# A change to a kernel

A Trainium2 kernel in raw Bass. Each change is traced through the code before it is run; then its result is given, and at the end why.

## The inputs

From the reference program:

~~~python
kernel_name = 'mk_xattn_ffn_d1_seqx_r2_bac3b0'
~~~

The reference program's inputs, by name, type and shape:

~~~text
x: float32 [8, 512, 512]
ctx_1024: float32 [8, 512, 512]
L0_xattn_W_proj: float32 [512, 512]
L0_xattn_b_proj: float32 [512]
L0_ffn_wf: float32 [512, 512]
L0_ffn_uf: float32 [512, 512]
L0_ffn_bf: float32 [512]
L0_ffn_wi: float32 [512, 512]
L0_ffn_ui: float32 [512, 512]
L0_ffn_bi: float32 [512]
L0_ffn_wc: float32 [512, 512]
L0_ffn_uc: float32 [512, 512]
L0_ffn_bc: float32 [512]
L0_ffn_wo: float32 [512, 512]
L0_ffn_uo: float32 [512, 512]
L0_ffn_bo: float32 [512]
L0_ffn_in_c: float32 [512]
~~~

## The kernel

This version passes the check below. Parts that the changes do not touch are left out, as marked.

~~~python
from contextlib import ExitStack
import concourse.bass as bass
from concourse import mybir
F32 = mybir.dt.float32
F32R = mybir.dt.float32r
ALU = mybir.AluOpType
ACT = mybir.ActivationFunctionType
P = 128
HEAD = 32
HPG = P // HEAD
WINDOW = 64
KEYS = P + 2 * WINDOW
EPS = 1e-5
NEG = -3.0e38
DMA = 16
def bass_xattn_ffn(nc, x, ctx_rows, ctx_t, w_proj, b_proj, w_gates, u_gates, biases, w_out, u_out, b_out, in_c,
                   out, x1_dram, x2t_dram):
    B, T, D = x.shape
    TT = T // P
    G = D // P
    SCALE = float(HEAD) ** -0.5
    NG = 3
    UNITS = NG * G
    TILES = B * TT
    SLOTS = TILES * G
    ALL_UNITS = B * UNITS
    KSTEPS = 2 * G
    KEY0 = [max(P * t - WINDOW, 0) for t in range(TT)]
    SEEN = [min(P * (t + 1) + WINDOW, T) - KEY0[t] for t in range(TT)]
    MASK0 = [WINDOW + KEY0[t] - (P * t - WINDOW) for t in range(TT)]
    MASKW = KEYS + 2 * WINDOW
    FIRST_CELL = G * TT + 3
    OWN_BANKS = FIRST_CELL + 1
    XR = 4
    PAIR = 2
    chunks = [(gt, u, k) for gt in range(NG) for u in range(2) for k in range(0, G, PAIR)]
    NCH = len(chunks)
    cell_order = [(u, k) for u in range(2) for k in range(G)]
# ... lines 39 to 41 left out
    state_read = max(j for j, (_, part) in enumerate(cell_order) if part >= G)
    first_of = {u: min(j for j, (v, _) in enumerate(cell_order) if v == u) for u in range(UNITS)}
    last_of = {u: max(j for j, (v, _) in enumerate(cell_order) if v == u) for u in range(UNITS)}
    products = [(b, j) for b in range(B) for j in range(len(cell_order))]
    PER_SLOT = len(cell_order) // (TT * G)
    def v_loads(i):
        return 1 if SEEN[i % TT] == KEYS else 2
    steps = []
    cells_done = 0
    gates_due = []
    def cells(n):
        nonlocal cells_done
        for b, j in products[cells_done:cells_done + n]:
            u, _ = cell_order[j]
            steps.append(("cell", (b, j)))
            if j == last_of[u]:
                steps.append(("gate", UNITS * b + u))
                gates_due.append(("blend", UNITS * b + u))
                if u == UNITS - 1:
                    gates_due.append(("state", G * b + G - 1))
            if j == state_read:
                gates_due.extend(("state", G * b + m) for m in range(G - 1))
        cells_done += min(n, len(products) - cells_done)
    def gates():
        while gates_due:
            steps.append(gates_due.pop(0))
    def tile_steps(kind, i):
        if 0 <= i < TILES:
            steps.append((kind, i))
    steps += [("load_x", 0), ("load_k", 0), ("load_x", 1), ("load_v", 0), ("load_x", 2)]
    steps += [("load_k", 1), ("load_v", 1)]
    steps += [("ln1", 0), ("ln1b", 0), ("bias", 0), ("query", 0), ("ln1", 1)]
    steps += [("score", 0), ("score", 1), ("exp", 0), ("recip", 0)]
    split_slots = [1 + 3 * c // 2 for c in range(NCH)]
    n = 0
    while cells_done < len(products):
        i, s = n // G, n % G
        if n + 1 in split_slots:
            steps.append(("load_w", split_slots.index(n + 1)))
        early = n <= FIRST_CELL
        if s == 0 and n > FIRST_CELL + 1:
            tile_steps("mult", i - 1)
        if s == 1 and early:
            tile_steps("resid", i - 1)
        if n < SLOTS:
            steps.append(("turn", n))
        if early:
            steps.append(("exp", n + 1))
        else:
            cells(2)
        if n + 2 < SLOTS:
            steps.append(("score", n + 2))
        if early:
            tile_steps(("proj", "query", "turn2", "spread")[s], (i - 1, i + 1, i - 1, i)[s])
        elif n + 1 < SLOTS:
            steps.append(("exp", n + 1))
        if n < SLOTS:
            steps.append(("value", n))
        gates()
        if n + 1 < SLOTS:
            steps.append(("recip", n + 1))
        if s == 0:
            tile_steps("ln1b", i + 1)
            tile_steps("bias", i + 1)
            if not early:
                tile_steps("proj", i - 1)
                tile_steps("resid", i - 1)
            tile_steps("load_k", i + 2)
            tile_steps("load_v", i + 1) if i > 0 else None
        if s == 1:
            tile_steps("stat2", i - 1)
# ... lines 113 to 120 left out
        if s == 3:
            if early:
                tile_steps("mult", i)
            else:
                tile_steps("spread", i)
        if n in split_slots:
            steps.append(("split", split_slots.index(n)))
        if n < G:
            steps.append(("state_low", n))
        if n >= FIRST_CELL:
            cells(PER_SLOT - 2)
# ... lines 132 to 135 left out
    RING = 8
# ... lines 137 to 143 left out
    H_RING = 6
    with ExitStack() as ctx:
        def sb(name, shape, dt):
            return ctx.enter_context(nc.sbuf_tensor(name, shape, dt))
        def pb(name):
            return ctx.enter_context(nc.psum_tensor(name, [P, 512], F32))
        def sem(name):
            return ctx.enter_context(nc.semaphore(name))
        gate_w = sb("gate_w", [P, NG, 2, 2, G, D], F32R)
        state = sb("state", [P, G, T], F32)
        with nc.sbuf_tensor("early_w", [P, 2 * G, D], F32) as early_w:
            raw_w = [early_w[:, k:k + PAIR, :] for k in range(0, 2 * G, PAIR)]
        RAW = len(raw_w)
# ... lines 157 to 163 left out
        xn = sb("xn", [P, D], F32)
        x2 = sb("x2", [P, D], F32)
        queries = sb("queries", [P, 2, G, P], F32)
        keys = sb("keys", [P, 2, G, KEYS], F32)
        values = sb("values", [P, 2, 2, D], F32)
        probs = sb("probs", [P, 2, HPG, KEYS], F32)
        probs_t = sb("probs_t", [P, 2 * HPG, P], F32)
        recip = sb("recip", [P, G, P], F32)
        attn = sb("attn", [P, G, P], F32)
        gate = sb("gate", [P, 2, T], F32)
        mask = sb("mask", [P, MASKW], F32)
        ident = sb("ident", [P, P], F32)
        bp_row = sb("bp_row", [P, D], F32)
        rowmin = sb("rowmin", [P, 2, HPG], F32)
        rowsum = sb("rowsum", [P, 2, G, HPG], F32)
        invsum = sb("invsum", [P, 2, G, HPG], F32)
        bias = sb("bias", [P, NG, G], F32)
        c0 = sb("c0", [P, G], F32)
# ... lines 182 to 190 left out
        rs2 = sb("rs2", [P, 2], F32)
        ps_a = [pb(f"ps_a{h}") for h in range(HPG)]
        ps_v = pb("ps_v")
        ps_m = pb("ps_m")
        ps_g = [pb("ps_g0"), pb("ps_g1")]
        x_in = [sem(f"x_in{r}") for r in range(XR)]
        k_in = [sem("k_in0"), sem("k_in1")]
        v_in = [sem("v_in0"), sem("v_in1")]
        w_in = [sem(f"w_in{c}") for c in range(NCH)]
        c_in = sem("c_in"); const_in = sem("const_in"); bp_in = sem("bp_in"); wp_in = sem("wp_in")
        x1_out = [sem(f"x1_out{r}") for r in range(XR)]
        x2t_out = [sem("x2t_out0"), sem("x2t_out1")]
        raw_in = sem("raw_in"); bo_in = sem("bo_in")
        x2t_in = {b: sem(f"x2t_in{b}") for b in range(B - 2)}
        x1_in = [sem(f"x1_in{r}") for r in range(X1_RING)]
        stored = [sem(f"stored{r}") for r in range(H_RING)]
        consts = sem("consts"); rstd1 = sem("rstd1"); rstd2 = sem("rstd2"); xr_ready = sem("xr_ready")
        inv = sem("inv"); w_lo = sem("w_lo"); summed = sem("summed")
        stat1 = sem("stat1"); aggr1 = sem("aggr1"); var1 = sem("var1"); ln1 = sem("ln1")
        masked = sem("masked"); inverted = sem("inverted"); turned_b = sem("turned_b")
        attn_t = sem("attn_t"); x1_done = sem("x1_done")
        stat2 = sem("stat2"); aggr2 = sem("aggr2"); var2 = sem("var2"); x2_done = sem("x2_done"); x2_lo = sem("x2_lo")
        in_gate = sem("in_gate"); kept = sem("kept"); cell = sem("cell"); c_lo = sem("c_lo")
        bias_half = sem("bias_half"); c_set = sem("c_set"); ps_set = sem("ps_set"); c2_set = sem("c2_set")
        out_lo = sem("out_lo"); emptied_ps = sem("emptied_ps"); last_summed = sem("last_summed")
        q_ready = sem("q_ready"); expd = sem("expd"); turned_a = sem("turned_a"); recip_out = sem("recip_out")
        x2_hi = sem("x2_hi"); w_hi = sem("w_hi"); gated = sem("gated"); c_hi = sem("c_hi"); c_init = sem("c_init")
        out_hi = sem("out_hi"); tanhed = sem("tanhed")
        q_turned = sem("q_turned"); scored = sem("scored"); turned = sem("turned"); valued = sem("valued")
        spread = sem("spread"); projected = sem("projected"); state_used = sem("state_used")
        x2_turned = sem("x2_turned"); gate_sum = sem("gate_sum")
        out_sum = sem("out_sum")
        raw_wo = keys[:, :, :, :].rearrange("p a g k -> p (a g k)").rearrange("p (k n) -> p k n", n=D)
        raw_uo = values[:, :, :, :].rearrange("p a c n -> p (a c) n")
        wo_hi, wo_lo = gate_w[:, 0, 0, 0], gate_w[:, 0, 0, 1]
        uo_hi, uo_lo = gate_w[:, 0, 1, 0], gate_w[:, 0, 1, 1]
        base = state
        probs_rows = probs[:, :, :, :].rearrange("p a h k -> p (a h k)").rearrange("p (r n) -> p r n", n=D)
        x1_ring = [probs_rows[:, r, :] for r in range(4)]
        x1_ring += [raw_wo[:, k, :] for k in range(G)] + [raw_uo[:, k, :] for k in range(G)]
        h_ring = [probs_t[:, HPG * r:HPG * (r + 1), :].rearrange("p a q -> p (a q)") for r in range(2)]
        h_ring += [xr[:, r, :] for r in range(XR)]
        x2t_home = {B - 1: x2t[(B - 1) % 2], B - 2: x2t[B % 2]}
        for r, b in enumerate(range(B - 3, 1, -1)):
            x2t_home[b] = gate_w[:, 1 + r // 2, r % 2]
        x2t_home[1] = x2t_home[B - 1]
        x2t_home[0] = x2t_home[B - 2]
        ps_turn = [ps_g if n < OWN_BANKS else ps_a for n in range(SLOTS)]
        ps_ring = ps_a + [ps_v, ps_m] + ps_g
        block = ctx.enter_context(nc.Block())
        def need(eng, s, n):
            if n > 0:
                eng.wait_ge(s, n)
        @block.sync
        def _(sp):
# ... lines 246 to 249 left out
            def load_x1(first, last):
                for o in range(first, last):
                    b, t = outs[o]
                    sp.dma_start(x1_ring[o % X1_RING], x1_rows[TT * b + t]).then_inc(x1_in[o % X1_RING], DMA)
            for kind, i in steps:
                b, t = (i // TT, i % TT) if isinstance(i, int) else (0, 0)
                if kind == "load_x":
                    need(sp, x1_out[i % XR], DMA * (i // XR))
                    need(sp, x2_done, i - XR + 1)
                    sp.dma_start(xr[:, i % XR, :], x_rows[i]).then_inc(x_in[i % XR], DMA)
                if kind == "load_k":
                    need(sp, scored, G * (i - 1))
                    sp.dma_start(keys[:, i % 2, :, 0:SEEN[t]], k_cols[b, :, :, KEY0[t]:KEY0[t] + SEEN[t]])\
                      .then_inc(k_in[i % 2], DMA)
                if kind == "load_v":
                    need(sp, valued, G * (i - 1))
                    rows = ctx_rows[b, KEY0[t]:KEY0[t] + SEEN[t], :]
                    if v_loads(i) == 1:
                        sp.dma_start(values[:, i % 2], rows.rearrange("(c p) n -> p c n", p=P)).then_inc(v_in[i % 2], DMA)
                    else:
                        sp.dma_start(values[:, i % 2, 0], rows[0:P, :]).then_inc(v_in[i % 2], DMA)
                        sp.dma_start(values[0:SEEN[t] - P, i % 2, 1], rows[P:SEEN[t], :]).then_inc(v_in[i % 2], DMA)
                    if i == 1:
                        sp.dma_start(wp[:, :, :], w_proj.rearrange("(k p) n -> p k n", p=P)).then_inc(wp_in, DMA)
                if kind == "load_w":
                    gt, u, k = chunks[i]
                    rows = (u_gates if u else w_gates)[gt][k * P:(k + PAIR) * P, :]
                    need(sp, w_lo, PAIR * (i - RAW + 1))
                    sp.dma_start(raw_w[i % RAW], rows.rearrange("(k p) n -> p k n", p=P)).then_inc(w_in[i], DMA)
                if kind == "ln2b":
                    sp.wait_ge(x1_done, i + 1)
# ... lines 281 to 285 left out
                if kind == "load_out":
                    sp.wait_ge(scored, SLOTS)
                    sp.wait_ge(valued, SLOTS)
                    sp.dma_start(raw_wo, w_out.rearrange("(k p) n -> p k n", p=P)).then_inc(raw_in, DMA)
                    sp.dma_start(raw_uo, u_out.rearrange("(k p) n -> p k n", p=P)).then_inc(raw_in, DMA)
                    sp.wait_ge(xr_ready, TILES)
                    sp.dma_start(bp_row[:, :], b_out.partition_broadcast(P)).then_inc(bo_in, DMA)
                    sp.wait_ge(turned, 2 * SLOTS)
                    for r in range(XR):
                        sp.wait_ge(x1_out[r], DMA * (TILES // XR))
                    load_x1(0, 4)
            def reload(b):
                for part in range(2):
                    sp.dma_start(x2t_home[b][:, part].bitcast(F32), x2t_dram[b, :, part]).then_inc(x2t_in[b], DMA)
# ... lines 300 to 329 left out
        def _(pool):
            pool.memset(ident[:, :], 0.0).then_inc(consts, 1)
            pool.memset(mask[:, :], 0.0).then_inc(consts, 1)
            pool.memset(half[:, :], -0.5).then_inc(consts, 1)
            pool.wait_ge(consts, 3)
            pool.affine_select(out=ident[:, :], in_=ident[:, :], compare_op=ALU.not_equal, fill=1.0,
                               base=0, pattern=[[-1, P]], channel_multiplier=1).then_inc(consts, 1)
            pool.affine_select(out=mask[:, :], in_=mask[:, :], compare_op=ALU.is_ge, fill=NEG,
                               base=-WINDOW, pattern=[[1, MASKW]], channel_multiplier=-1).then_inc(consts, 1)
            pool.wait_ge(consts, 5)
            pool.affine_select(out=mask[:, :], in_=mask[:, :], compare_op=ALU.is_ge, fill=NEG,
                               base=3 * WINDOW, pattern=[[-1, MASKW]], channel_multiplier=1).then_inc(consts, 1)
            for kind, i in steps:
                if kind == "ln1":
                    pool.wait_ge(var1, i + 1)
                    pool.tensor_tensor(rs1[:, i % 2:i % 2 + 1], ve1[:, i % 2:i % 2 + 1], half[:, :], ALU.pow)\
                        .then_inc(rstd1, 1)
                if kind == "bias":
                    pool.wait_ge(ln1, i + 1)
                    if i == 0:
                        pool.wait_ge(bp_in, DMA)
                    pool.tensor_tensor(xr[:, i % XR, :], xr[:, i % XR, :], bp_row[:, :], ALU.add).then_inc(xr_ready, 1)
                if kind == "split":
                    gt, u, k0 = chunks[i]
                    for k in range(k0, k0 + PAIR):
                        pool.wait_ge(w_hi, PAIR * i + k - k0 + 1)
                        pool.tensor_tensor(gate_w[:, gt, u, 1, k, :], raw_w[i % RAW][:, k - k0, :],
                                           gate_w[:, gt, u, 0, k, :].bitcast(F32), ALU.subtract).then_inc(w_lo, 1)
                if kind == "recip":
                    pool.wait_ge(inverted, i + 1)
                    need(pool, spread, i // G)
                    pool.tensor_copy(recip[:, i % G, :].rearrange("p (h d) -> p h d", h=HPG),
                                     invsum[:, i // G % 2, i % G, :].unsqueeze(2).to_broadcast([P, HPG, HEAD]))\
                        .then_inc(inv, 1)
                if kind == "stat2":
                    pool.wait_ge(var2, i + 1)
                    pool.tensor_tensor(rs2[:, i % 2:i % 2 + 1], ve2[:, i % 2:i % 2 + 1], half[:, :], ALU.pow)\
                        .then_inc(rstd2, 1)
            for o in range(len(outs) - 1):
                pool.wait_ge(tanhed, o + 1)
                pool.wait_ge(x1_in[o % X1_RING], DMA * (o // X1_RING + 1))
                row = h_ring[o % H_RING]
                pool.tensor_tensor(row, row, x1_ring[o % X1_RING], ALU.add).then_inc(summed, 1)
        @block.tensor
        def _(pe):
            def product(ps, lhs, rhs, start, stop):
                pe.matmul(ps, lhs[0], rhs[0], start=start, stop=False)
                pe.matmul(ps, lhs[0], rhs[1], start=False, stop=False)
                return pe.matmul(ps, lhs[1], rhs[0], start=False, stop=stop)
            pe.wait_ge(consts, 4)
            for kind, i in steps:
                if kind == "query":
                    pe.wait_ge(ln1, i + 1)
                    need(pe, q_ready, i)
                    need(pe, x1_done, i - 1)
                    for g in range(G):
                        mm = pe.transpose(ps_m[:, g * P:(g + 1) * P], xn[:, g * P:(g + 1) * P], ident[:, :])
                    mm.then_inc(q_turned, 1)
                if kind == "score":
                    tile, g = i // G, i % G
                    if g == 0:
                        pe.wait_ge(k_in[tile % 2], DMA * (tile // 2 + 1))
                        pe.wait_ge(q_ready, tile + 1)
                    need(pe, masked, HPG * i)
                    if i - 2 >= OWN_BANKS:
                        pe.wait_ge(turned_a, i - 1)
                        pe.wait_ge(turned_b, i - 1)
                    seen = SEEN[tile % TT]
                    for h in range(HPG):
                        rows = slice(HEAD * h, HEAD * (h + 1))
                        mm = pe.matmul(ps_a[h][:, 0:seen], queries[rows, tile % 2, g, :], keys[rows, tile % 2, g, 0:seen],
                                       start=True, stop=True)
                    mm.then_inc(scored, 1)
                if kind == "turn":
                    if i >= OWN_BANKS:
                        pe.wait_ge(masked, HPG * min(i + 2, SLOTS))
                    else:
                        if i == 0:
                            pe.wait_ge(ps_set, 2)
                        need(pe, turned_a, i)
                        need(pe, turned_b, i)
                    for h in range(HPG):
                        pe.wait_ge(expd, HPG * i + h + 1)
                        for c in range(2):
                            at_ = ((h % 2) * 2 + c) * P
                            some = min(SEEN[i // G % TT] - c * P, P)
                            mm = pe.transpose(ps_turn[i][h // 2][0:some, at_:at_ + P],
                                              probs[:, i % 2, h, c * P:c * P + some], ident[:, :])
                        if h % 2 == 1:
                            mm.then_inc(turned, 1)
                if kind == "value":
                    tile, g = i // G, i % G
                    pe.wait_ge(turned_a, i + 1)
                    pe.wait_ge(turned_b, i + 1)
                    if g == 0:
                        pe.wait_ge(v_in[tile % 2], DMA * sum(v_loads(j) for j in range(tile % 2, tile + 1, 2)))
                        need(pe, attn_t, tile)
                    for c in range(2):
                        some = min(SEEN[tile % TT] - c * P, P)
                        for h in range(HPG):
                            mm = pe.matmul(ps_v[HEAD * h:HEAD * (h + 1), g * P:(g + 1) * P],
                                           values[0:some, tile % 2, c, g * P + HEAD * h:g * P + HEAD * (h + 1)],
                                           probs_t[0:some, 2 * h + c, :], start=(c == 0), stop=(c == 1))
                    mm.then_inc(valued, 1)
                if kind == "spread":
                    pe.wait_ge(inv, G * (i + 1))
                    need(pe, q_ready, min(i + 2, TILES))
                    need(pe, x2_lo, i)
                    for g in range(G):
                        mm = pe.transpose(ps_m[:, g * P:(g + 1) * P], recip[:, g, :], ident[:, :])
                    mm.then_inc(spread, 1)
                if kind == "proj":
                    if i == 0:
                        pe.wait_ge(wp_in, DMA)
                    pe.wait_ge(attn_t, i + 1)
                    for k in range(G):
                        mm = pe.matmul(ps_m[:, :], attn[:, k, :], wp[:, k, :], start=(k == 0), stop=(k == G - 1))
                    mm.then_inc(projected, 1)
                if kind == "turn2":
                    pe.wait_ge(x2_done, i + 1)
                    need(pe, q_ready, min(i + 3, TILES))
                    for k in range(G):
                        mm = pe.transpose(ps_m[:, k * P:(k + 1) * P], x2[:, k * P:(k + 1) * P], ident[:, :])
                    mm.then_inc(x2_turned, 1)
                if kind == "cell":
                    b, j = i
                    u, part = cell_order[j]
                    m, gt, k = u // NG, u % NG, part % G
                    if j == 0:
                        pe.wait_ge(w_lo, PAIR * NCH)
                        pe.wait_ge(turned_a, OWN_BANKS)
                        pe.wait_ge(turned_b, OWN_BANKS)
                        pe.wait_ge(x2_lo, TT * (b + 1))
                    if j == first_of[u]:
                        need(pe, gated, UNITS * b + u - 1)
                    if u == 0 and part >= G:
                        pe.wait_ge(c_lo, G * b + k + 1)
                    if part < G:
                        moving = (x2t[b % 2][:, 0, k, :], x2t[b % 2][:, 1, k, :])
                    else:
                        moving = (state_hi[:, k, :], state_lo[:, k, :])
                    w = gate_w[:, gt, part // G, :, k, m * P:(m + 1) * P]
                    mm = product(ps_g[u % 2][:, :], (w[:, 0, :], w[:, 1, :]), moving, j == first_of[u], j == last_of[u])
                    if j == last_of[u]:
                        mm.then_inc(gate_sum, 1)
                    if j == state_read:
                        mm.then_inc(state_used, 1)
            for j, (b, t) in enumerate(items):
                ps = ps_ring[j % RING]
# ... lines 479 to 487 left out
                if b != "base" and b < B - 2:
                    pe.wait_ge(x2t_in[b], 2 * DMA)
                cols = slice(t * P, (t + 1) * P)
                for k in range(G):
                    if b == "base":
                        mm = product(ps[:, :], (state_hi[:, k, cols], state_lo[:, k, cols]),
                                     (uo_hi[:, k, :], uo_lo[:, k, :]), k == 0, k == G - 1)
                    else:
                        mm = product(ps[:, :], (x2t_home[b][:, 0, k, cols], x2t_home[b][:, 1, k, cols]),
                                     (wo_hi[:, k, :], wo_lo[:, k, :]), k == 0, k == G - 1)
                mm.then_inc(out_sum, 1)
        @block.scalar
        def _(act):
# ... lines 501 to 505 left out
            for m in range(G):
                act.wait_ge(c_set, m + 1)
                act.activation(state_hi[:, m, :], state[:, m, :], ACT.Identity, bias=c0[:, m:m + 1]).then_inc(c_hi, 1)
            act.wait_ge(c2_set, 1)
            for m in range(G):
                act.activation(state[:, m, :], state[:, m, :], ACT.Identity, bias=c2[:, m:m + 1]).then_inc(c_init, 1)
            for kind, i in steps:
                if kind == "query":
                    act.wait_ge(q_turned, i + 1)
                    need(act, scored, G * (i - 1))
                    act.activation(queries[:, i % 2], ps_m[:, :].rearrange("p (g q) -> p g q", g=G), ACT.Copy)\
                       .then_inc(q_ready, 1)
                if kind == "exp":
                    need(act, inverted, i - 2 * G + 1)
                    for h in range(HPG):
                        act.wait_ge(masked, HPG * i + h + 1)
                        row = probs[:, i % 2, h, 0:SEEN[i // G % TT]]
                        act.activation(row, row, ACT.Exp, bias=rowmin[:, i % 2, h:h + 1], scale=-1.0,
                                       accum_out=rowsum[:, i // G % 2, i % G, h:h + 1]).then_inc(expd, 1)
                if kind == "turn":
                    act.wait_ge(turned, 2 * i + 1)
                    need(act, valued, i)
                    act.activation(probs_t[:, 0:HPG, :], ps_turn[i][0][:, :].rearrange("p (a q) -> p a q", a=HPG), ACT.Copy)\
                       .then_inc(turned_a, 1)
                if kind == "spread":
                    act.wait_ge(spread, i + 1)
                    need(act, projected, i)
                    act.activation(attn[:, :, :], ps_m[:, :].rearrange("p (g q) -> p g q", g=G), ACT.Copy)\
                       .then_inc(recip_out, 1)
                if kind == "turn2":
# ... lines 536 to 540 left out
                    act.activation(x2t[b % 2][:, 0, :, t * P:(t + 1) * P], ps_m[:, :].rearrange("p (k q) -> p k q", k=G),
                                   ACT.Copy).then_inc(x2_hi, 1)
                if kind == "split":
                    gt, u, k0 = chunks[i]
                    act.wait_ge(w_in[i], DMA)
                    for k in range(k0, k0 + PAIR):
                        act.activation(gate_w[:, gt, u, 0, k, :], raw_w[i % RAW][:, k - k0, :], ACT.Copy)\
                           .then_inc(w_hi, 1)
                if kind == "gate":
                    b, m, gt = i // UNITS, i % UNITS // NG, i % NG
                    act.wait_ge(gate_sum, i + 1)
                    if i == 0:
                        act.wait_ge(bias_half, 1)
                    if gt == 2:
                        act.wait_ge(in_gate, G * b + m + 1)
                    else:
                        need(act, cell, G * b + m)
                    act.activation(gate[:, min(gt, 1), :], ps_g[i % 2][:, :], ACT.Tanh, bias=bias[:, gt, m:m + 1],
                                   scale=1.0 if gt == 0 else 0.5).then_inc(gated, 1)
                    if i == ALL_UNITS - 3:
                        act.wait_ge(raw_in, 2 * DMA)
                        for k in range(2 * G):
                            hi, raw = (wo_hi, raw_wo) if k < G else (uo_hi, raw_uo)
                            act.activation(hi[:, k % G, :], raw[:, k % G, :], ACT.Copy).then_inc(out_hi, 1)
                if kind == "state":
                    b, m = i // G, i % G
                    act.wait_ge(state_used, b + 1)
                    act.wait_ge(cell, i + 1)
                    act.activation(state_hi[:, m, :], state[:, m, :], ACT.Copy, scale=0.5).then_inc(c_hi, 1)
            for o in range(len(outs)):
                row = h_ring[o % H_RING]
                act.wait_ge(emptied_ps, TT + o + 1)
                act.activation(row, row, ACT.Tanh).then_inc(tanhed, 1)
        @block.vector
        def _(dve):
            for r in range(2):
                dve.memset(ps_g[r][:, :], 0.0).then_inc(ps_set, 1)
            for m in range(G):
                dve.memset(state[:, m, :], 0.0).then_inc(c_set, 1)
            dve.wait_ge(c_in, DMA)
            dve.tensor_scalar(c2[:, :], c0[:, :], 2.0, None, ALU.mult).then_inc(c2_set, 1)
            dve.wait_ge(consts, 6)
            for kind, i in steps:
                if kind == "ln1":
# ... lines 585 to 589 left out
                    dve.wait_ge(aggr1, i + 1)
                    need(dve, rstd1, i - 1)
                    dve.tensor_scalar(ve1[:, r:r + 1], mv1[:, r, 1:2], EPS, None, ALU.add).then_inc(var1, 1)
                if kind == "ln1b":
                    r = i % 2
                    dve.wait_ge(rstd1, i + 1)
                    need(dve, q_turned, i)
                    dve.tensor_scalar(xn[:, :], xr[:, i % XR, :], mv1[:, r, 0:1], rs1[:, r:r + 1],
                                      ALU.subtract, ALU.mult).then_inc(ln1, 1)
                if kind == "score":
                    t = i // G % TT
                    dve.wait_ge(scored, i + 1)
                    need(dve, expd, HPG * (i - 1))
                    for h in range(HPG):
                        dve.tensor_tensor_reduce(probs[:, i % 2, h, 0:SEEN[t]], ps_a[h][:, 0:SEEN[t]],
                                                 mask[:, MASK0[t]:MASK0[t] + SEEN[t]], -SCALE, -NEG, ALU.add, ALU.min,
                                                 rowmin[:, i % 2, h:h + 1]).then_inc(masked, 1)
                if kind == "recip":
                    r, g = i // G % 2, i % G
                    dve.wait_ge(expd, HPG * (i + 1))
                    need(dve, inv, i - 2 * G + 1)
                    dve.reciprocal(invsum[:, r, g, :], rowsum[:, r, g, :]).then_inc(inverted, 1)
                if kind == "turn":
                    dve.wait_ge(turned, 2 * i + 2)
                    need(dve, valued, i)
                    dve.tensor_copy(probs_t[:, HPG:2 * HPG, :], ps_turn[i][1][:, :].rearrange("p (a q) -> p a q", a=HPG))\
                       .then_inc(turned_b, 1)
                if kind == "mult":
                    dve.wait_ge(recip_out, i + 1)
                    dve.wait_ge(valued, G * (i + 1))
                    rows = attn[:, :, :].rearrange("p g q -> p (g q)")
                    dve.tensor_tensor(rows, ps_v[:, :], rows, ALU.mult).then_inc(attn_t, 1)
                if kind == "resid":
                    row = xr[:, i % XR, :]
# ... lines 624 to 626 left out
                if kind == "stat2":
# ... lines 628 to 633 left out
                    dve.wait_ge(aggr2, i + 1)
                    need(dve, rstd2, i - 1)
                    dve.tensor_scalar(ve2[:, r:r + 1], mv2[:, r, 1:2], EPS, None, ALU.add).then_inc(var2, 1)
                if kind == "ln2b":
                    r = i % 2
                    dve.wait_ge(rstd2, i + 1)
                    need(dve, x2_turned, i)
                    dve.tensor_scalar(x2[:, :], xr[:, i % XR, :], mv2[:, r, 0:1], rs2[:, r:r + 1],
                                      ALU.subtract, ALU.mult).then_inc(x2_done, 1)
# ... lines 643 to 648 left out
                if kind == "state_low":
                    if i == 0:
                        dve.wait_ge(const_in, DMA * NG)
                        dve.tensor_scalar(bias[:, 1:NG, :], bias[:, 1:NG, :], 0.5, None, ALU.mult).then_inc(bias_half, 1)
                    dve.wait_ge(c_hi, i + 1)
                    dve.tensor_scalar(state_lo[:, i, :], state_hi[:, i, :].bitcast(F32), -1.0, c0[:, i:i + 1],
# ... lines 655 to 700 left out
def kernel(x, ctx_1024, L0_xattn_W_proj, L0_xattn_b_proj, L0_ffn_wf, L0_ffn_uf, L0_ffn_bf, L0_ffn_wi,
# ... lines 702 to 705 left out
    def transposed(a):
        return np.ascontiguousarray(np.swapaxes(np.asarray(a), -1, -2))
    def columns(a):
        return np.ascontiguousarray(np.asarray(a).reshape(-1, P).T)
# ... lines 710 to 720 left out
    d = {n: nc.dram_tensor(n, a.shape, mybir.dt.from_np(a.dtype), kind="ExternalInput").ap()
         for n, a in arrays.items()}
    out = nc.dram_tensor("out", arrays["x"].shape, F32, kind="ExternalOutput").ap()
    x1_dram = nc.dram_tensor("x1_dram", arrays["x"].shape, F32, kind="Internal").ap()
    B, T, D = arrays["x"].shape
    x2t_dram = nc.dram_tensor("x2t_dram", (B, P, 2, D // P, T), F32, kind="Internal").ap()
# ... lines 727 to 732 left out
~~~

## The check

Each version is built for the chip and then run in the instruction-level simulator with its race detector on. The run must end, and the outputs must be finite and agree with the reference within bounds. A version can fail by a data race, a semaphore race, a deadlock, NaN or inf, wrong values, a read of memory that it has not written, or a refusal by the build. The simulator fills memory that was never written with NaN and refuses most reads of bytes that still belong to an earlier tile.

## Change 1, to the kernel above

~~~diff
--- before.py
+++ after.py
@@ -29,6 +29,16 @@
     SEEN = [min(P * (t + 1) + WINDOW, T) - KEY0[t] for t in range(TT)]
     MASK0 = [WINDOW + KEY0[t] - (P * t - WINDOW) for t in range(TT)]
     MASKW = KEYS + 2 * WINDOW
+    OWN0 = [P * t - KEY0[t] for t in range(TT)]
+    BLK = 32
+    SIDES = []
+    for t in range(TT):
+        blocks = [(0, 0, 0), (0, 1, BLK), (1, 1, BLK)] if t > 0 else []
+        if t < TT - 1:
+            right = OWN0[t] + P
+            blocks += [(2, 2, right), (3, 2, right), (3, 3, right + BLK)]
+        SIDES.append(blocks)
+    SIDE_Q = [slice(WINDOW if t == 0 else 0, WINDOW if t == TT - 1 else P) for t in range(TT)]
     FIRST_CELL = G * TT + 3
     OWN_BANKS = FIRST_CELL + 1
     XR = 4
@@ -45,7 +55,7 @@
     products = [(b, j) for b in range(B) for j in range(len(cell_order))]
     PER_SLOT = len(cell_order) // (TT * G)
     def v_loads(i):
-        return 1 if SEEN[i % TT] == KEYS else 2
+        return 1 + (i % TT > 0) + (i % TT < TT - 1)
     steps = []
     cells_done = 0
     gates_due = []
@@ -71,7 +81,7 @@
     steps += [("load_x", 0), ("load_k", 0), ("load_x", 1), ("load_v", 0), ("load_x", 2)]
     steps += [("load_k", 1), ("load_v", 1)]
     steps += [("ln1", 0), ("ln1b", 0), ("bias", 0), ("query", 0), ("ln1", 1)]
-    steps += [("score", 0), ("score", 1), ("exp", 0), ("recip", 0)]
+    steps += [("score", 0), ("score", 1), ("exp", 0), ("recip", 0), ("sides", 0)]
     split_slots = [1 + 3 * c // 2 for c in range(NCH)]
     n = 0
     while cells_done < len(products):
@@ -100,6 +110,7 @@
         gates()
         if n + 1 < SLOTS:
             steps.append(("recip", n + 1))
+            steps.append(("sides", n + 1))
         if s == 0:
             tile_steps("ln1b", i + 1)
             tile_steps("bias", i + 1)
@@ -167,7 +178,7 @@
         keys = sb("keys", [P, 2, G, KEYS], F32)
         values = sb("values", [P, 2, 2, D], F32)
         probs = sb("probs", [P, 2, HPG, KEYS], F32)
-        probs_t = sb("probs_t", [P, 2 * HPG, P], F32)
+        probs_t = sb("probs_t", [P, 3 * HPG, P], F32)
         recip = sb("recip", [P, G, P], F32)
         attn = sb("attn", [P, G, P], F32)
         gate = sb("gate", [P, 2, T], F32)
@@ -211,7 +222,7 @@
         attn_t = sem("attn_t"); x1_done = sem("x1_done")
         stat2 = sem("stat2"); aggr2 = sem("aggr2"); var2 = sem("var2"); x2_done = sem("x2_done"); x2_lo = sem("x2_lo")
         in_gate = sem("in_gate"); kept = sem("kept"); cell = sem("cell"); c_lo = sem("c_lo")
-        bias_half = sem("bias_half"); c_set = sem("c_set"); ps_set = sem("ps_set"); c2_set = sem("c2_set")
+        bias_half = sem("bias_half"); c_set = sem("c_set"); c2_set = sem("c2_set")
         out_lo = sem("out_lo"); emptied_ps = sem("emptied_ps"); last_summed = sem("last_summed")
         q_ready = sem("q_ready"); expd = sem("expd"); turned_a = sem("turned_a"); recip_out = sem("recip_out")
         x2_hi = sem("x2_hi"); w_hi = sem("w_hi"); gated = sem("gated"); c_hi = sem("c_hi"); c_init = sem("c_init")
@@ -235,7 +246,7 @@
             x2t_home[b] = gate_w[:, 1 + r // 2, r % 2]
         x2t_home[1] = x2t_home[B - 1]
         x2t_home[0] = x2t_home[B - 2]
-        ps_turn = [ps_g if n < OWN_BANKS else ps_a for n in range(SLOTS)]
+        ps_turn = [ps_g[n % 2] if n < OWN_BANKS else ps_a[0] for n in range(SLOTS)]
         ps_ring = ps_a + [ps_v, ps_m] + ps_g
         block = ctx.enter_context(nc.Block())
         def need(eng, s, n):
@@ -263,12 +274,14 @@
                       .then_inc(k_in[i % 2], DMA)
                 if kind == "load_v":
                     need(sp, valued, G * (i - 1))
-                    rows = ctx_rows[b, KEY0[t]:KEY0[t] + SEEN[t], :]
-                    if v_loads(i) == 1:
-                        sp.dma_start(values[:, i % 2], rows.rearrange("(c p) n -> p c n", p=P)).then_inc(v_in[i % 2], DMA)
-                    else:
-                        sp.dma_start(values[:, i % 2, 0], rows[0:P, :]).then_inc(v_in[i % 2], DMA)
-                        sp.dma_start(values[0:SEEN[t] - P, i % 2, 1], rows[P:SEEN[t], :]).then_inc(v_in[i % 2], DMA)
+                    own = P * t
+                    sp.dma_start(values[:, i % 2, 0], ctx_rows[b, own:own + P, :]).then_inc(v_in[i % 2], DMA)
+                    if t > 0:
+                        sp.dma_start(values[0:WINDOW, i % 2, 1], ctx_rows[b, own - WINDOW:own, :])\
+                          .then_inc(v_in[i % 2], DMA)
+                    if t < TT - 1:
+                        sp.dma_start(values[WINDOW:P, i % 2, 1], ctx_rows[b, own + P:own + P + WINDOW, :])\
+                          .then_inc(v_in[i % 2], DMA)
                     if i == 1:
                         sp.dma_start(wp[:, :, :], w_proj.rearrange("(k p) n -> p k n", p=P)).then_inc(wp_in, DMA)
                 if kind == "load_w":
@@ -290,7 +303,8 @@
                     sp.dma_start(raw_uo, u_out.rearrange("(k p) n -> p k n", p=P)).then_inc(raw_in, DMA)
                     sp.wait_ge(xr_ready, TILES)
                     sp.dma_start(bp_row[:, :], b_out.partition_broadcast(P)).then_inc(bo_in, DMA)
-                    sp.wait_ge(turned, 2 * SLOTS)
+                    sp.wait_ge(turned, SLOTS)
+                    sp.wait_ge(turned_b, SLOTS)
                     for r in range(XR):
                         sp.wait_ge(x1_out[r], DMA * (TILES // XR))
                     load_x1(0, 4)
@@ -339,6 +353,8 @@
             pool.wait_ge(consts, 5)
             pool.affine_select(out=mask[:, :], in_=mask[:, :], compare_op=ALU.is_ge, fill=NEG,
                                base=3 * WINDOW, pattern=[[-1, MASKW]], channel_multiplier=1).then_inc(consts, 1)
+            pool.memset(probs_t[:, HPG:3 * HPG, :], 0.0).then_inc(consts, 1)
+            pool.memset(values[0:WINDOW, 0, 1], 0.0).then_inc(consts, 1)
             for kind, i in steps:
                 if kind == "ln1":
                     pool.wait_ge(var1, i + 1)
@@ -393,7 +409,6 @@
                     need(pe, masked, HPG * i)
                     if i - 2 >= OWN_BANKS:
                         pe.wait_ge(turned_a, i - 1)
-                        pe.wait_ge(turned_b, i - 1)
                     seen = SEEN[tile % TT]
                     for h in range(HPG):
                         rows = slice(HEAD * h, HEAD * (h + 1))
@@ -401,35 +416,34 @@
                                        start=True, stop=True)
                     mm.then_inc(scored, 1)
                 if kind == "turn":
+                    own = OWN0[i // G % TT]
                     if i >= OWN_BANKS:
-                        pe.wait_ge(masked, HPG * min(i + 2, SLOTS))
+                        pe.wait_ge(masked, min(HPG * (i + 1) + 1, HPG * SLOTS))
                     else:
-                        if i == 0:
-                            pe.wait_ge(ps_set, 2)
-                        need(pe, turned_a, i)
-                        need(pe, turned_b, i)
+                        need(pe, turned_a, i - 1)
                     for h in range(HPG):
                         pe.wait_ge(expd, HPG * i + h + 1)
-                        for c in range(2):
-                            at_ = ((h % 2) * 2 + c) * P
-                            some = min(SEEN[i // G % TT] - c * P, P)
-                            mm = pe.transpose(ps_turn[i][h // 2][0:some, at_:at_ + P],
-                                              probs[:, i % 2, h, c * P:c * P + some], ident[:, :])
-                        if h % 2 == 1:
-                            mm.then_inc(turned, 1)
+                        mm = pe.transpose(ps_turn[i][:, h * P:(h + 1) * P], probs[:, i % 2, h, own:own + P], ident[:, :])
+                    mm.then_inc(turned, 1)
                 if kind == "value":
                     tile, g = i // G, i % G
                     pe.wait_ge(turned_a, i + 1)
                     pe.wait_ge(turned_b, i + 1)
+                    if i == 0:
+                        pe.wait_ge(consts, 8)
                     if g == 0:
                         pe.wait_ge(v_in[tile % 2], DMA * sum(v_loads(j) for j in range(tile % 2, tile + 1, 2)))
                         need(pe, attn_t, tile)
-                    for c in range(2):
-                        some = min(SEEN[tile % TT] - c * P, P)
-                        for h in range(HPG):
-                            mm = pe.matmul(ps_v[HEAD * h:HEAD * (h + 1), g * P:(g + 1) * P],
-                                           values[0:some, tile % 2, c, g * P + HEAD * h:g * P + HEAD * (h + 1)],
-                                           probs_t[0:some, 2 * h + c, :], start=(c == 0), stop=(c == 1))
+                    for h in range(HPG):
+                        d = slice(g * P + HEAD * h, g * P + HEAD * (h + 1))
+                        pe.matmul(ps_v[HEAD * h:HEAD * (h + 1), g * P:(g + 1) * P], values[:, tile % 2, 0, d],
+                                  probs_t[:, h, :], start=True, stop=False)
+                    side = SIDE_Q[tile % TT]
+                    for h in range(HPG):
+                        d = slice(g * P + HEAD * h, g * P + HEAD * (h + 1))
+                        mm = pe.matmul(ps_v[HEAD * h:HEAD * (h + 1), g * P + side.start:g * P + side.stop],
+                                       values[:, tile % 2, 1, d], probs_t[:, HPG * (1 + i % 2) + h, side],
+                                       start=False, stop=True)
                     mm.then_inc(valued, 1)
                 if kind == "spread":
                     pe.wait_ge(inv, G * (i + 1))
@@ -458,7 +472,6 @@
                     if j == 0:
                         pe.wait_ge(w_lo, PAIR * NCH)
                         pe.wait_ge(turned_a, OWN_BANKS)
-                        pe.wait_ge(turned_b, OWN_BANKS)
                         pe.wait_ge(x2_lo, TT * (b + 1))
                     if j == first_of[u]:
                         need(pe, gated, UNITS * b + u - 1)
@@ -523,9 +536,9 @@
                         act.activation(row, row, ACT.Exp, bias=rowmin[:, i % 2, h:h + 1], scale=-1.0,
                                        accum_out=rowsum[:, i // G % 2, i % G, h:h + 1]).then_inc(expd, 1)
                 if kind == "turn":
-                    act.wait_ge(turned, 2 * i + 1)
+                    act.wait_ge(turned, i + 1)
                     need(act, valued, i)
-                    act.activation(probs_t[:, 0:HPG, :], ps_turn[i][0][:, :].rearrange("p (a q) -> p a q", a=HPG), ACT.Copy)\
+                    act.activation(probs_t[:, 0:HPG, :], ps_turn[i][:, :].rearrange("p (a q) -> p a q", a=HPG), ACT.Copy)\
                        .then_inc(turned_a, 1)
                 if kind == "spread":
                     act.wait_ge(spread, i + 1)
@@ -573,8 +586,6 @@
                 act.activation(row, row, ACT.Tanh).then_inc(tanhed, 1)
         @block.vector
         def _(dve):
-            for r in range(2):
-                dve.memset(ps_g[r][:, :], 0.0).then_inc(ps_set, 1)
             for m in range(G):
                 dve.memset(state[:, m, :], 0.0).then_inc(c_set, 1)
             dve.wait_ge(c_in, DMA)
@@ -609,11 +620,17 @@
                     dve.wait_ge(expd, HPG * (i + 1))
                     need(dve, inv, i - 2 * G + 1)
                     dve.reciprocal(invsum[:, r, g, :], rowsum[:, r, g, :]).then_inc(inverted, 1)
-                if kind == "turn":
-                    dve.wait_ge(turned, 2 * i + 2)
-                    need(dve, valued, i)
-                    dve.tensor_copy(probs_t[:, HPG:2 * HPG, :], ps_turn[i][1][:, :].rearrange("p (a q) -> p a q", a=HPG))\
-                       .then_inc(turned_b, 1)
+                if kind == "sides":
+                    dve.wait_ge(expd, HPG * (i + 1))
+                    need(dve, valued, i - 1)
+                    if i == 0:
+                        dve.wait_ge(consts, 8)
+                    ring = slice(HPG * (1 + i % 2), HPG * (2 + i % 2))
+                    for queries_of, keys_of, col in SIDES[i // G % TT]:
+                        q = slice(BLK * queries_of, BLK * (queries_of + 1))
+                        turn = dve.transpose(probs_t[BLK * keys_of:BLK * (keys_of + 1), ring, q],
+                                             probs[q, i % 2, :, col:col + BLK])
+                    turn.then_inc(turned_b, 1)
                 if kind == "mult":
                     dve.wait_ge(recip_out, i + 1)
                     dve.wait_ge(valued, G * (i + 1))
~~~

### Trace

1. Hunks, in order.
 - `OWN0`, `BLK`, `SIDES`, `SIDE_Q`: new tables of 32-wide side blocks.
 - `v_loads`: 1 plus one per existing side.
 - Steps: `("sides", i)` after each `recip`.
 - `probs_t`: 8 to 12 rows of 128 floats.
 - `ps_set` is removed, with its memsets and wait.
 - `ps_turn`: one bank per slot, `ps_g[n % 2]` early and `ps_a[0]` later.
 - `load_v`: own rows into chunk 0, left into partitions 0-63 and right into 64-127 of chunk 1.
 - `load_out`: waits on `turned` and `turned_b`, `SLOTS` each.
 - Pool: two memsets, so `consts` ends at 8.
 - PE: `score`, `turn`, `value` and `cell` waits and operands.
 - ACT `turn` count; DVE `turn` replaced by `sides`.

2. Shapes. The `s` tuple has four entries, so G = 4. The 512-column banks fit T = 512, so TT = 4 is used below; then FIRST_CELL = 19 and OWN_BANKS = 20. KEY0 is 0, 64, 192, 320; SEEN is 192, 256, 256, 192; OWN0 is 0, 64, 64, 64. The own slice `own:own + P` ends at 128, 192, 192, 192, always inside SEEN.

3. Do the side blocks cover every unmasked weight? For an interior tile MASK0 = 64, so mask column is k + 128 for key k relative to the tile. The two selects keep `p - 64 <= k <= p + 64`. Keys -64..-33 need p <= 31, giving block (0,0,0). Keys -32..-1 need p <= 63: (0,1,32) and (1,1,32). Keys 128..159 need p >= 64: (2,2) and (3,2). Keys 160..191 need p >= 96: (3,3). The list is exact. For t = 0, `right` = 128, ending at 192 = SEEN. For t = 3 only columns 0..63 are read.

4. Transpose operands. Input `probs[q, i % 2, :, col:col + BLK]` is [32, 4, 32]; output `probs_t[keys, ring, q]` is [32, 4, 32]. The VectorE transpose, by the Trainium skill, turns 32x32 blocks independently, SBUF to SBUF. Each head is one block, so head h stays in row h, transposed. Partition starts are multiples of 32. There is one tensor input, so the two-quadrant hang condition cannot apply to it. The skill does not say whether fp32 with three-dimensional patterns is taken by the builder; this remains a small build risk.

5. Can stale or unwritten bytes reach the side product? `probs_t[:, HPG:3 * HPG, :]` is zeroed. Regions no block ever writes (for example partitions 0-63 at queries 64-127, or 64-127 at queries 0-63) stay zero. At t = 0, left blocks keep tile t = 3's data at queries 0-63, but `SIDE_Q[0]` is 64:128, where partitions 0-63 are zero. At t = 3 the slice is 0:64, where partitions 64-127 are zero.

6. The other factor: `values[:, tile % 2, 1, d]` is read over all 128 partitions. Tile 0 loads only 64-127; 0-63 come from `pool.memset(values[0:WINDOW, 0, 1], 0.0)`. Tile 3 (slot 1) finds 64-127 from tile 1. Tile 4 (slot 0) finds 0-63 from tile 2. All finite, multiplied by zero. The first read follows `pe.wait_ge(consts, 8)`. Load 2 overwrites the memset bytes only after `valued` >= 4, hence after value 0.

7. `v_in`: DMAs per tile are 2, 3, 3, 2 and `v_loads` gives 2, 3, 3, 2. Waits for slot 0 are 32, then 80 at tile 2; for slot 1, 48 then 80. The reload of a slot waits for its earlier reader, so no foreign increments fill the count.

8. Does growing `consts` disturb `dve.wait_ge(consts, 6)`? Increments 7 and 8 come from later Pool instructions. The skill states strict FIFO per Q7 and completion only when all eight cores are done; instruction 7 cannot complete before 6. Six still means the mask is ready.

9. PSUM early. Turn i writes `ps_g[i % 2]`; `need(pe, turned_a, i - 1)` means slots 0..i-2 are evacuated, and i-2 is the previous user. Four full 128x128 transposes write all 512 columns, so the old zero fill is unnecessary. Cells start after turn 19 and wait `turned_a` >= 20. Dropped `turned_b` waits guarded VectorE reads of PSUM that no longer exist.

10. PSUM late, i = 20: turn 20 writes `ps_a[0]`, last written by score 21 head 0. The wait is masked >= 4*21 + 1 = 85: slot 21's head 0 has been reduced. VectorE may still read `ps_a[1..3]`, other banks. Score 22 waits `turned_a` >= 21, so ACT has left the bank. Score 21 needs no such wait, since turn 19 used `ps_g`. Last slot: min gives HPG*SLOTS, attainable.

11. Accumulation. Heads occupy different 32-partition quadrants; each `start=True` clears only its quadrant of `ps_v`, then sets columns g*128..g*128+127. Side products with `start=False` follow the same quadrant's own product, on a subset of set columns, so they add. Columns 0-63 at t = 0 never see `stop=True`; `last_mm` has no observable effect by the skill.

12. Reuse of `probs_t`. Sides i writes ring i % 2 after `need(dve, valued, i - 1)`, covering value i-2. ACT's own rows wait `valued` >= i. Value i waits both counters at i+1, and `turned_b` rises on the last block of each in-order VectorE group.

13. Reuse of `probs`. Score i+2 on VectorE overwrites what sides i read. Sides i is emitted in iteration i-1, score i+2 in iteration i, so it is earlier on the same strict FIFO queue; a later instruction's writes follow an earlier one's reads. The PE reader is covered too: score i+2 follows turn i on PE, and VectorE waits `scored` >= i+3. ACT's exp i+2 waits on `masked` from that score.

14. Deadlock? Sides n+1 waits exp n+1 (recip n+1 already did) and value n-1, both earlier in the step list. Value n waits sides n, from iteration n-1. First pass: sides 0 waits only exp 0 and Pool's unconditional prologue. Each of these waits points back in the list.

15. The tail. `probs` is reloaded as `x1_ring` only after `turned` and `turned_b` reach SLOTS, covering both readers. `h_ring` takes rows 0-7 of `probs_t`; its writers' waits are left out, though out_sum follows all values on PE.

16. Space: 2 KiB more per partition. Lines 157-163 and 182-190 are left out, so no total can be formed. `early_w` is released before `probs_t` is allocated, and only later tensors shift.

17. Weighing. No fault was found. The riskiest access is the side product reading half-filled tiles, closed by the two memsets and `SIDE_Q`; next is the VectorE overwrite of `probs`, closed by queue order. Remaining doubt lies in the transpose's acceptance and unseen space. The forecast is a pass.

Verdict before the run: it passes the check (chance of passing: 83 in 100).

### Result

The version failed with a data race.

~~~text
RaceCondition: Single-core race (core 0)
WRITE(probs) without proper synchronization with prior op READ(probs) which is DVE instruction #30, but this WRITE is only synchronized with DVE instructions through #28.
Prior Instruction I-10716 : DVE StreamTranspose wait:S[consts]>=8 out=[dt.float32@probs_t_set+98880:[[1536, 32], [128, 4], [1, 32]]] in=[dt.float32@probs_set+131200:[[2048, 32], [256, 4], [1, 32]]] 
Current Instruction I-10721 : DVE TENSOR_TENSOR_REDUCE_ADD_MIN wait:S[expd]>=4 out=[dt.float32@probs_set:[[2048, 128], [1, 192]], dt.float32@rowmin_set:[[8, 128], [1, 1]]] in=[dt.float32@ps_a0_set:[[512, 128], [1, 192]], dt.float32@mask_set+128:[[384, 128], [1, 192]], 300000000000000000000000000000000000000, -0.1767766952966369] isa_opcode=174 verify=True op_name=TENSOR_TENSOR_REDUCE_ADD_MIN rd1_en=True subdim=0 shape=CustomDveShape.TTSS imm2=0.0 row=1 perf_max=0 stateful=False 
~~~

## Trying a fix

The message pairs the first transpose of `sides` 0, DVE #30, reading `probs` at partition 64, column 128, with `score` 2 head 0, which waits `expd` >= 4 and overwrites slot 0. Step 13 named this pair and trusted queue order. The check wants a semaphore: `score` 2 also waits `scored` >= 3, and PE issued that score after `masked` >= 8, so #28 is `score` 1's last reduce. #29 is reciprocal 0; nothing covers #30 or its two followers. The change's `dve.transpose` made VectorE a reader of `probs` without a return wait. A repair must hold `score` i until `sides` i-2 has finished: `turned_b` >= i-1, raised by the group's last transpose. Waiting in `score` covers all heads and both slots; `load_out` already waits on `turned_b`.

~~~diff
--- before.py
+++ after.py
@@ -612,4 +612,5 @@
                     dve.wait_ge(scored, i + 1)
                     need(dve, expd, HPG * (i - 1))
+                    need(dve, turned_b, i - 1)
                     for h in range(HPG):
                         dve.tensor_tensor_reduce(probs[:, i % 2, h, 0:SEEN[t]], ps_a[h][:, 0:SEEN[t]],
~~~

At `score` i the count i-1 is reached by `sides` i-2, emitted one iteration earlier, while `sides` i-1 comes later in the queue; so the wait is attainable and no foreign increment fills it. `sides` i over `sides` i-2 in `probs_t` is already ordered through `valued`. Space is unchanged. What remains is what the early stop hid: columns of `ps_v` without `stop=True`, the `probs_t` tail and left-out waits. A pass is likely. Chance of passing: 82 in 100.

The patched version passed the check.

The run confirms the cause and that the rest of the change passes the check; the patched version was not run on a chip. The wait cures the fault: it adds the one completion edge that was missing and keeps every part of the change. A wait for the same count before PE's `score` i should order the pair too, through `scored`; that form was not run.

## Why change 1 failed

The rule comes from the message: order on the VectorE queue does not count as synchronization between a read and a later overwrite. Before the change `expd` and `scored` covered ACT and PE, the printed readers of `probs` in the attention steps.

The effect on a chip is unclear. The Trainium skill calls VectorE strict FIFO, but says its drain does not make a same-engine read-after-write safe; the hazard here is a write-after-read.

The trace in hindsight. Step 13 went wrong. It found the exact pair, then closed it with "a later instruction's writes follow an earlier one's reads". That was assumed from issue order, and the skill's drain warning was not weighed.

The printed code gave a hint, though for reads of bytes just written: it waits even between one engine's own instructions, as Pool does at `pool.wait_ge(consts, 3)`, and probably VectorE at `dve.wait_ge(aggr1, i + 1)`, whose increment is not printed. Following score 2's two waits backwards would have shown that neither includes sides 0.

Step 17 repeated the error by naming "queue order" as what closes this overwrite. Step 4's doubt about the transpose being accepted is answered: the failing version already built and issued it. Step 16's doubt about space is answered too, since the patched version passes.

To carry over. When work moves onto an engine that also overwrites its source buffer later, follow the overwriting instruction's semaphore waits back to that new read; under this checker, order on the VectorE queue does not replace such a wait.
